# A change to a kernel

A Trainium2 kernel in raw Bass. Each change is traced through the code before it is run; then its result is given, and at the end why.

## The inputs

From the reference program:

~~~python
kernel_name = 'mk_lm_tower_d2_tok_ids768_r4_0a9972'
~~~

The reference program's inputs, by name, type and shape:

~~~text
x: int32 [32, 128]
L0_tok_emb_table: float32 [50257, 192]
L0_tok_ln_gamma: float32 [192]
L0_tok_ln_beta: float32 [192]
L0_attn_w_qkv: float32 [192, 576]
L0_attn_b_qkv: float32 [576]
L0_attn_w_proj: float32 [192, 192]
L0_attn_b_proj: float32 [192]
L0_ffn_Wqk: float32 [192, 384]
L0_ffn_bqk: float32 [384]
L0_ffn_Wv: float32 [3, 192, 64]
L0_ffn_bv: float32 [3, 64]
L0_ffn_conv_w: float32 [64, 1, 3]
L0_ffn_conv_b: float32 [64]
L0_ffn_glob: float32 [4, 64]
L0_ffn_pos_bias: float32 [64, 64]
L0_ffn_Wg1: float32 [192, 32]
L0_ffn_bg1: float32 [32]
L0_ffn_Wg2: float32 [32, 3]
L0_ffn_bg2: float32 [3]
L0_ffn_Wp: float32 [192, 192]
L0_ffn_bp: float32 [192]
L1_attn_ln_w: float32 [192]
L1_attn_w_comp: float32 [192, 128]
L1_attn_w_qkv: float32 [128, 576]
L1_attn_w_reso: float32 [128, 48]
L1_attn_qn_w: float32 [16]
L1_attn_kn_w: float32 [16]
L1_attn_w_outgate: float32 [128, 192]
L1_attn_head_decay: float32 [12]
L1_attn_temperature: float32 [1]
L1_attn_w_proj: float32 [192, 192]
L1_attn_memn_w: float32 [192]
L1_attn_ffn_ln_w: float32 [192]
L1_attn_w1: float32 [192, 512]
L1_attn_w2: float32 [192, 512]
L1_attn_w3: float32 [512, 192]
L1_ffn_ln1_g: float32 [192]
L1_ffn_ln1_b: float32 [192]
L1_ffn_in_proj_w: float32 [576, 192]
L1_ffn_in_proj_b: float32 [576]
L1_ffn_out_proj_w: float32 [192, 192]
L1_ffn_out_proj_b: float32 [192]
L1_ffn_ln2_g: float32 [192]
L1_ffn_ln2_b: float32 [192]
L1_ffn_router_w: float32 [8, 192]
L1_ffn_router_b: float32 [8]
L1_ffn_w1: float32 [8, 192, 768]
L1_ffn_b1: float32 [8, 768]
L1_ffn_w2: float32 [8, 768, 192]
L1_ffn_b2: float32 [8, 192]
~~~

## The kernel

This version passes the check below. Parts that the changes do not touch are left out, as marked.

~~~python
from contextlib import ExitStack
import concourse.bass as bass
import numpy as np
from concourse import mybir
F32 = mybir.dt.float32
BF16 = mybir.dt.bfloat16
I32 = mybir.dt.int32
U32 = mybir.dt.uint32
ALU = mybir.AluOpType
ACT = mybir.ActivationFunctionType
X = mybir.AxisListType.X
RMAX = bass.bass_isa.ReduceOp.max
RADD = bass.bass_isa.ReduceOp.add
P = 128
T = 32
D = 192
# ... lines 17 to 22 left out
TE, HE = 3, 64
LAT, HID = 128, 512
E, FF = 8, 768
FC = FF // P
# ... lines 27 to 30 left out
def per(g, n, k):
    return g * n + k
# ... lines 33 to 45 left out
        return np.eye(P, dtype=np.float32)
# ... lines 47 to 74 left out
def tower(nc, a, out):
    with ExitStack() as ctx:
# ... lines 77 to 80 left out
        bank = [ctx.enter_context(nc.psum_tensor(f"bank{i}", [P, 512], F32)) for i in range(8)]
# ... lines 82 to 426 left out
        def tensor_attn(pe):
# ... lines 428 to 508 left out
            def scores(t):
# ... lines 510 to 512 left out
                for j in range(4):
# ... lines 514 to 516 left out
                    s = slice(32 * j, 32 * j + 32)
# ... lines 518 to 522 left out
            def times_v(t):
# ... lines 524 to 528 left out
                nc.tensor.matmul(ps[:, 0:D], ones_m128[:, :], vq, start=True, stop=False, skip_group_check=True)
                for j in range(4):
                    for k in range(3):
                        head = 4 * k + j
                        mm = nc.tensor.matmul(ps[:, head * DH:(head + 1) * DH], pq[:, (4 * t + j) % 16, k * P:(k + 1) * P],
                                              vq[:, head * DH:(head + 1) * DH], start=False,
                                              stop=(j == 3 and k == 2), skip_group_check=True)
# ... lines 536 to 564 left out
        def scalar_attn(act):
# ... lines 566 to 571 left out
            for g in range(NG):
                for o in range(6):
# ... lines 574 to 577 left out
                    nc.scalar.activation(tq[:, o, :], bank[1 + r % 5][:, :], ACT.Identity, bias=bqk[:, o:o + 1],
# ... lines 579 to 582 left out
            for g in range(NG):
                for u in range(16):
                    act.wait_ge(b_bias, 16 * g + u + 1)
                    for k in range(3):
                        s = bank[u % 4][:, k * P:(k + 1) * P]
                        ins = nc.scalar.activation(s, s, ACT.Exp, bias=nbias[:, u, k:k + 1], scale=col(SS),
# ... lines 589 to 626 left out
        W = Region(R2)
# ... lines 628 to 638 left out
        W = Region(R3)
# ... lines 640 to 646 left out
        WID = D + 2
# ... lines 648 to 662 left out
        loads_f = [
# ... lines 664 to 667 left out
            (fw_p[:, 0, :], AP["L0_ffn_Wp"][0:P, :]), (fw_p[0:HE, 1, :], AP["L0_ffn_Wp"][P:D, :]),
            (fw_p[HE:P, 1, :], AP["L0_ffn_Wp"][P:D, :]),
            (fw_g2, AP["L0_ffn_Wg2"].rearrange("a b -> (a b)").partition_broadcast(P)), (fb_g2, rows("L0_ffn_bg2")),
            (fb_qk[:, 0:1], column("L0_ffn_bqk", 0, P)), (fb_qk[:, 1:2], column("L0_ffn_bqk", D, P)),
            (fb_qk[0:HE, 2:3], column("L0_ffn_bqk", P, HE)), (fb_qk[0:HE, 3:4], column("L0_ffn_bqk", D + P, HE)),
            (fb_qk[HE:P, 2:3], column("L0_ffn_bqk", P, HE)), (fb_qk[HE:P, 3:4], column("L0_ffn_bqk", D + P, HE)),
            (fb_vg[:, 0:D], AP["L0_ffn_bv"].rearrange("e n -> (e n)").partition_broadcast(P)),
            (fb_vg[:, D:VG], rows("L0_ffn_bg1")), (fb_p, rows("L0_ffn_bp")),
            (f_conv[0:HE, :], AP["L0_ffn_conv_w"].rearrange("n a k -> n (a k)")),
            (f_convb[0:HE, :], column("L0_ffn_conv_b", 0, HE)), (f_mask, AP["causal"]),
        ]
        loads_l = [
# ... lines 680 to 684 left out
            (l_fnw[0:HE, 1:2], column("L1_attn_ffn_ln_w", P, HE)), (l_fnw[HE:P, 1:2], column("L1_attn_ffn_ln_w", P, HE)),
# ... lines 686 to 689 left out
        for dst, name in ((lw_1b, "L1_attn_w1"), (lw_2b, "L1_attn_w2")):
            for n in range(2):
                loads_l.append((dst[HE * n:HE * (n + 1), :].rearrange("p (f n) -> p f n", f=2),
# ... lines 693 to 704 left out
        for dst, name in ((x_ln2g, "L1_ffn_ln2_g"), (x_ln2b, "L1_ffn_ln2_b")):
            loads_m += [(dst[:, 0:1], column(name, 0, P)), (dst[0:HE, 1:2], column(name, P, HE)),
                        (dst[HE:P, 1:2], column(name, P, HE))]
# ... lines 708 to 732 left out
        def in_turns(eng, first, second, over=lambda: None):
            with eng.Fori(0, NG) as g:
                alternate(*[first(g, a) for a in streams])
                alternate(*[second(g, a) for a in streams])
                over()
        def in_turns_apart(eng, first, second, over=lambda: None, at_start=lambda: (), at_end=lambda: ()):
            p0, p1 = streams
            alternate(first(0, p0), iter(at_start()))
            over()
            with eng.Fori(0, NG - 1) as g:
                alternate(first(g, p1), second(g, p0))
                alternate(first(g + 1, p0), second(g, p1))
                over()
            alternate(first(NG - 1, p1), second(NG - 1, p0))
            alternate(second(NG - 1, p1), iter(at_end()))
            over()
        def in_turns_routed(eng, first, second, routed, over=lambda: None, at_start=lambda: ()):
            p0, p1 = streams
            alternate(first(0, p0, False), iter(at_start()))
            over()
            alternate(first(0, p1, False), second(0, p0, False))
            alternate(first(1, p0, True), second(0, p1, False))
            over()
            with eng.Fori(1, NG - 1) as g:
                alternate(first(g, p1, True), second(g, p0, True))
                alternate(first(g + 1, p0, True), second(g, p1, True))
                over()
            alternate(first(NG - 1, p1, True), second(NG - 1, p0, True))
# ... lines 761 to 792 left out
        def take_turned(a, b, dst, ready, scale=None, bias=None):
# ... lines 794 to 796 left out
            for c in range(2):
                kw = {} if bias is None else {"bias": bias[0:C, c:c + 1]}
# ... lines 799 to 801 left out
        def turn_doubled(a, src, b, ready):
            for i in range(M):
                w = slice(NM + i * P, NM + (i + 1) * P)
                nc.tensor.transpose(a.bank[b][:, i * P:(i + 1) * P], src[:, i, 0:P], ident[:, :])
                for n in range(2):
                    mm = nc.tensor.matmul(a.bank[b][HE * n:HE * (n + 1), w], src[:, i, P:D], ident[:, :], start=True, stop=True)
# ... lines 808 to 908 left out
        def vector_f_1(v, ch, g, a, f):
# ... lines 910 to 914 left out
            q0 = a.qkT[0:HE, 0, :].rearrange("p (t n) -> p t n", t=M)
            qc = a.qc[0:HE, :].rearrange("p (t n) -> p t n", t=M)
            ch.step(nc.vector.tensor_scalar(qc, q0, f_conv[0:HE, 1:2], f_convb[0:HE, 0:1], ALU.mult, ALU.add))
            ch.step(nc.vector.scalar_tensor_tensor(out=qc[:, :, 1:P], in0=q0[:, :, 0:P - 1], scalar=f_conv[0:HE, 0:1],
                                                   in1=qc[:, :, 1:P], op0=ALU.mult, op1=ALU.add))
            nc.vector.scalar_tensor_tensor(out=qc[:, :, 0:P - 1], in0=q0[:, :, 1:P], scalar=f_conv[0:HE, 2:3],
# ... lines 921 to 934 left out
        def vector_f_2(v, ch, g, a, f):
# ... lines 936 to 949 left out
            for i in range(M):
                v.wait_ge(f.scores, per(g, M, i + 1))
                for b, at in (((0, slice(0, 3, 2)), (1, slice(1, 2))), ((2, slice(0, 1)), (3, slice(1, 3))))[i]:
                    n = 2 if at in (slice(0, 3, 2), slice(1, 3)) else 1
                    ins = nc.vector.scalar_tensor_tensor(
                        out=a.s[:, i, at, :], in0=a.bank[b][:, 0:n * P].rearrange("p (e n) -> p e n", e=n),
                        scalar=HE ** -0.5, in1=f_mask.unsqueeze(1).to_broadcast([P, n, P]), op0=ALU.mult, op1=ALU.add)
# ... lines 957 to 982 left out
        def tensor_f_1(pe, g, a, f):
# ... lines 984 to 986 left out
            product(a, fw_qk, slice(0, P), a.bank[3][:, 0:NM]).then_inc(f.qk_p, 1)
# ... lines 988 to 995 left out
            for o, b in enumerate((P, D + P)):
                for c in range(2):
                    for i in range(M):
                        mm = nc.tensor.matmul(a.bank[1][HE * i:HE * (i + 1), o * P:(o + 1) * P], fw_qk[0:C, c, b:b + HE],
                                              a.xT[0:C, c, i * P:(i + 1) * P], start=(c == 0), stop=(c == 1))
            mm.then_inc(f.qk_p, 1)
            product(a, fw_qk, slice(D, D + P), a.bank[0][:, 0:NM]).then_inc(f.qk_p, 1)
# ... lines 1003 to 1005 left out
            lo, hi = slice(0, HE), slice(HE, P)
            t0, t1 = slice(0, P), slice(P, 2 * P)
# ... lines 1008 to 1015 left out
        def tensor_f_2(pe, g, a, f):
# ... lines 1017 to 1023 left out
            for i in range(M):
                pe.wait_ge(f.turned, per(g, M, i + 1))
                b = a.bank[2 * i + 1]
                for e in range(2):
                    nc.tensor.matmul(b[HE * e:HE * (e + 1), 0:P], a.vv[:, i, e * HE:(e + 1) * HE], a.pt[:, i, e, :], start=True,
                                     stop=True)
                nc.tensor.matmul(b[HE * i:HE * (i + 1), P:2 * P], a.vv[:, i, 2 * HE:D], a.pt[:, i, 2, :], start=True,
                                 stop=True).then_inc(f.y_p, 1)
            for i in range(M):
                half = slice(HE * i, HE * (i + 1))
# ... lines 1034 to 1038 left out
        def scalar_f_1(act, g, a, f):
# ... lines 1040 to 1043 left out
            nc.scalar.activation(a.qkT[:, 0, :], a.bank[3][:, 0:NM], ACT.Identity, bias=fb_qk[:, 0:1]).then_inc(f.qk, 1)
# ... lines 1045 to 1048 left out
            for o in range(2):
                ins = nc.scalar.activation(a.qkT[:, 2 + o, 0:P], a.bank[1][:, o * P:(o + 1) * P], ACT.Identity,
                                           bias=fb_qk[:, 2 + o:3 + o])
            ins.then_inc(f.qk, 1)
            act.wait_ge(f.qk_p, per(g, 3, 3))
            nc.scalar.activation(a.qkT[:, 1, :], a.bank[0][:, 0:NM], ACT.Identity, bias=fb_qk[:, 1:2]).then_inc(f.qk, 1)
        def scalar_f_2(act, g, a, f):
            act.wait_ge(f.gate_in, per(g, 2, 2))
            nc.scalar.activation(a.ge, a.gt, ACT.Exp).then_inc(f.gate_exp, 1)
            for i in range(M):
                act.wait_ge(f.rowmax, per(g, M, i + 1))
                for e in range(TE):
                    s = a.s[:, i, e, :]
                    ins = nc.scalar.activation(s, s, ACT.Exp, bias=a.nm[:, i, e:e + 1], accum_out=a.rsum[:, i, e:e + 1])
# ... lines 1063 to 1068 left out
            for i in range(M):
                act.wait_ge(f.y_p, per(g, M, i + 1))
                half = slice(HE * i, HE * (i + 1))
# ... lines 1072 to 1256 left out
        def vector_l_1(v, ch, g, a, f):
# ... lines 1258 to 1283 left out
            for i in range(M):
                w = slice(384 * i, 384 * i + 384)
# ... lines 1286 to 1291 left out
            for i in range(M):
                v.wait_ge(f.features_exp, per(g, M, i + 1))
                w = slice(384 * i, 384 * i + 384)
# ... lines 1295 to 1357 left out
        def products(pe, g, a, f, i):
# ... lines 1359 to 1362 left out
            for k in range(3):
                for j in range(4):
                    s = slice(32 * j, 32 * j + 32)
# ... lines 1366 to 1381 left out
        def hidden(a, f, p):
            for wa, wb, out in ((lw_1a, lw_1b, slice(0, NM)), (lw_2a, lw_2b, slice(NM, 2 * NM))):
# ... lines 1384 to 1386 left out
                for n in range(2):
                    s = slice(HE * n, HE * (n + 1))
# ... lines 1389 to 1391 left out
        def tensor_l_1(pe, g, a, f):
# ... lines 1393 to 1396 left out
            product(a, lw_comp, slice(0, LAT), a.bank[1][:, 0:NM]).then_inc(f.lat_p, 1)
# ... lines 1398 to 1454 left out
        def scalar_l_1(act, g, a, f):
# ... lines 1456 to 1477 left out
            for i in range(M):
                act.wait_ge(f.features_in, per(g, M, i + 1))
                w = slice(384 * i, 384 * i + 384)
# ... lines 1481 to 1518 left out
        W = Region(R2)
# ... lines 1520 to 1668 left out
        def scores(pe, g, a, f, i, done, turned):
            for k in range(3):
                for j in range(4):
                    sl = slice(32 * j, 32 * j + 32)
# ... lines 1673 to 1676 left out
        def m_features(a, f, n):
            for o in (2 * n, 2 * n + 1):
                mm = product(a, mw_qk, slice(o * P, (o + 1) * P), a.bank[1 + n][:, (o % 2) * NM:(o % 2 + 1) * NM])
# ... lines 1680 to 1756 left out
        def scalar_m_1(act, g, a, f, prev):
            act.wait_ge(f.xT_p, per(g, 1, 1))
            take_turned(a, 0, a.xT, f.xT, scale=m_ln1g, bias=m_ln1b)
            yield
            for n, o in enumerate((4, 5, 0, 1, 2, 3)):
# ... lines 1762 to 1764 left out
                ins = nc.scalar.activation(a.m_qk[:, o, :], a.bank[1 + o // 2][:, (o % 2) * NM:(o % 2 + 1) * NM], ACT.Identity,
                                           bias=mb_qk[:, o:o + 1], **kw)
# ... lines 1767 to 1779 left out
        def scalar_m_2(act, g, a, f, prev):
# ... lines 1781 to 1787 left out
            act.wait_ge(f.T3_p, per(g, 1, 1))
            take_turned(a, 3, a.xT, f.T3, scale=m_ln2g, bias=m_ln2b)
            yield
            act.wait_ge(f.r_lg, per(g, 1, 1))
            nc.scalar.activation(a.r_eg, a.r_lg, ACT.Exp).then_inc(f.r_eg, 1)
        def scalar_routed(act, g, a, f):
            yield
        NR = 2 * P
        NT = NR // P
        NP = T * P // NR
        NX = (2 * T * P + E * (NR - 1)) // NR
        B3 = 3
        assert NX % B3 == 0
        TURNS = NX // B3
        PAIRS = FC // 2
        XR = E * T * P + NR
        xs = nc.dram_tensor("moe_rows_in", (XR, WID), F32).ap()
        acc = nc.dram_tensor("moe_sum", (T * P + NR, D), F32).ap()
        W = Region(R1)
        W0 = Region(R2, R2_used)
        homes = [W0, W, W]
        xw_1a, xw_1b = [h.take(FC * P) for h in homes], [h.take(PAIRS * P) for h in homes]
        xw_2 = [h.take(FC * D).rearrange("p (f n) -> p f n", f=FC) for h in homes]
        x_T, x_in = [chunks2(W.take(2 * NR)) for _ in range(B3)], [h.take(NT * (WID + HE)).rearrange("p (t d) -> p t d", t=NT)
                                                            for h in homes]
        xb_1, xb_2 = [h.take(FC) for h in homes], [h.take(D) for h in homes]
        assert W0.at <= l_at
        W = Region(R3[:, R3_used:])
        x_hid = [W.take(NR) for _ in range(FC)]
        regions = [Region(WK)]
        x_ng, x_end = take(E), take(E)
        x_more, x_steps = take(E * NP).rearrange("p (e n) -> p e n", e=E), take(NP)
        x_which, x_whose = [take(NX * E).rearrange("p (k e) -> p k e", e=E) for _ in range(2)]
        x_ex, x_from, x_row = take(NX), take(NX), take(NX)
        x_exi, x_rowi = take(NX).bitcast(I32), take(NX).bitcast(I32)
        x_y = [take(NT * D).rearrange("p (t d) -> p t d", t=NT) for _ in range(B3)]
        x_z = [take(NT) for _ in range(B3)]
        x_id = [take(NT).bitcast(I32) for _ in range(B3)]
        x_sel_r, x_pos_p, x_read, x_dup, x_turned, x_xT, x_up, x_gelu, x_dn, x_out, x_add, x_end_st, s_zero = [
            sem("x_" + n) for n in ("sel", "pos_p", "read", "dup", "turned", "xT", "up", "gelu", "dn", "out", "add", "end_st",
                                    "zero")]
        x_w, x_x = [[sem(f"x_{n}{b}") for b in range(B3)] for n in ("w", "x")]
        x_sc = [sem(f"x_sc{b}") for b in range(2)]
        def vector_x(v, ch):
            nc.vector.memset(amx[:, :], 0.0).then_inc(x_sel_r, 1)
            v.wait_ge(x_pos_p, 1)
            tot = bank[0][:, 400:400 + E]
            ch.step(nc.vector.tensor_scalar(x_steps, l_cnt[:, 0:NP], NR + 1 / 32, -NR - 3 / 64, ALU.mult, ALU.add))
            ch.step(nc.vector.tensor_tensor(x_more, tot.unsqueeze(2).to_broadcast([P, E, NP]),
                                            x_steps.unsqueeze(1).to_broadcast([P, E, NP]), ALU.is_gt))
            ch.step(nc.vector.tensor_reduce(x_ng, x_more, X, ALU.add))
            ch.step(nc.vector.tensor_copy(x_end, x_ng))
            for e in range(1, E):
                ch.step(nc.vector.tensor_tensor(x_end[:, e:e + 1], x_end[:, e:e + 1], x_end[:, e - 1:e], ALU.add))
            group = l_cnt[:, 0:NX]
            ch.step(nc.vector.tensor_tensor(x_which, group.unsqueeze(2).to_broadcast([P, NX, E]),
                                            x_end.unsqueeze(1).to_broadcast([P, NX, E]), ALU.is_gt))
            ch.step(nc.vector.tensor_reduce(x_ex, x_which, X, ALU.add))
            nc.vector.tensor_scalar(x_from, x_ex, float(E - 1), None, ALU.min)
            ch.step(nc.vector.tensor_tensor(x_whose, x_which, x_ng.unsqueeze(1).to_broadcast([P, NX, E]), ALU.mult))
            nc.vector.tensor_copy(x_exi, x_from)
            ch.step(nc.vector.tensor_reduce(x_row, x_whose, X, ALU.add))
            ch.step(nc.vector.tensor_tensor(x_row, group, x_row, ALU.subtract))
            ch.step(nc.vector.tensor_scalar(x_row, x_row, -1.0, float(NR), ALU.add, ALU.mult))
            ch.step(nc.vector.scalar_tensor_tensor(out=x_row, in0=x_ex, scalar=float(T * P), in1=x_row, op0=ALU.mult, op1=ALU.add))
            ch.step(nc.vector.tensor_scalar(x_row, x_row, float(E * T * P), None, ALU.min))
            nc.vector.tensor_copy(x_rowi, x_row).then_inc(x_read, 1)
            ch.step(nc.vector.memset(amx[:, :], 0.0))
            nc.vector.memset(amx[:, :], 0.0).then_inc(x_out, 1)
            ch.clear()
            def outputs(g, h, first=False):
                if not first:
                    v.wait_ge(x_add, per(g, 32 * B3, 32 * (h - 2)))
                w = lambda t: x_in[h][:, t, 1:2]
                v.wait_ge(x_w[h], per(g, 96, 96))
                for t in range(NT):
                    nc.vector.tensor_scalar(x_y[h][:, t, :], xb_2[h], w(t), None, ALU.mult)
                ch.step(nc.vector.scalar_tensor_tensor(out=x_z[h], in0=x_in[h][:, :, 1], scalar=0.0, in1=r_dump, op0=ALU.is_equal,
                                                       op1=ALU.mult))
                ch.step(nc.vector.tensor_tensor(x_z[h], x_z[h], x_in[h][:, :, 0], ALU.max))
                nc.vector.tensor_copy(x_id[h], x_z[h])
                v.wait_ge(x_dn, per(g, B3, h + 1))
                for t in range(NT):
                    ins = nc.vector.scalar_tensor_tensor(out=x_y[h][:, t, :], in0=bank[4 + t][:, 0:D], scalar=w(t),
                                                         in1=x_y[h][:, t, :], op0=ALU.mult, op1=ALU.add)
                ins.then_inc(x_out, 1)
            def doubled(g, h):
                v.wait_ge(x_x[h], per(g, 16, 16))
                nc.vector.tensor_copy(x_in[h][:, :, WID:WID + HE], x_in[h][:, :, WID - HE:WID]).then_inc(x_dup, 1)
            doubled(0, 0)
            for h in range(B3):
                doubled(*((0, h + 1) if h < B3 - 1 else (1, 0)))
                outputs(0, h, True)
            ch.step(nc.vector.memset(amx[:, :], 0.0))
            ch.clear()
            with v.Fori(1, TURNS - 1) as g:
                for h in range(B3):
                    doubled(*((g, h + 1) if h < B3 - 1 else (g + 1, 0)))
                    outputs(g, h)
                ch.step(nc.vector.memset(amx[:, :], 0.0))
                ch.clear()
            for h in range(B3):
                if h < B3 - 1:
                    doubled(TURNS - 1, h + 1)
                outputs(TURNS - 1, h)
        def pool_x(pool):
            for k in range(NX):
                pool.wait_ge(x_out, k + 2)
                for t in range(NT):
                    pool.indirect_dma_start(out=acc, out_offset=bass.IndirectOffsetOnAxis(
                        ap=x_id[k % B3][:, t:t + 1].bitcast(U32), axis=0), in_=x_y[k % B3][:, t, :], in_offset=None,
                        compute_op=ALU.add).then_inc(x_add, 16)
                pool.wait_ge(x_add, 32 * (k + 1))
        def sync_x(sp):
            def load_weights(g, h):
                e = sp.value_load(x_exi[0:1, bass.ds(g * B3 + h, 1)], min_val=0, max_val=E - 1)
                load_expert(h, bass.ds(e, 1), bass.ds(e * FC, FC))
            def load_expert(h, one, biases):
                w1 = AP["L1_ffn_w1"][one]
                for dst, src in ((xw_1a[h], w1[:, 0:P, :].rearrange("a p n -> p (a n)")),
                                 (xw_1b[h][0:HE], w1[:, P:D, 0:PAIRS * P].rearrange("a p n -> p (a n)")),
                                 (xw_1b[h][HE:P], w1[:, P:D, PAIRS * P:FC * P].rearrange("a p n -> p (a n)")),
                                 (xw_2[h], AP["L1_ffn_w2"][one].rearrange("a (f p) n -> p (a f) n", f=FC)),
                                 (xb_1[h], AP["L1_ffn_b1"][:, biases]),
                                 (xb_2[h], AP["L1_ffn_b2"][one].rearrange("a d -> (a d)").partition_broadcast(P))):
                    sp.dma_start(dst, src, allow_slow_non_contiguous=True).then_inc(x_w[h], 16)
            def load_rows_of(g, h):
                r = sp.value_load(x_rowi[0:1, bass.ds(g * B3 + h, 1)], min_val=0, max_val=E * T * P)
                sp.dma_start(x_in[h][:, :, 0:WID], xs[bass.ds(r, NR), :].rearrange("(t p) d -> p t d", p=P)
                             ).then_inc(x_x[h], 16)
            sp.wait_ge(s_loop, L_ENDS)
            load_expert(0, slice(0, 1), slice(0, FC))
            sp.wait_ge(x_sc[0], 80 * NG)
            sp.wait_ge(x_sc[1], 80 * NG)
            sp.dma_start(x_in[0][:, :, 0:WID], xs[0:NR, :].rearrange("(t p) d -> p t d", p=P)).then_inc(x_x[0], 16)
            sp.wait_ge(x_read, 1)
            for h in range(1, B3):
                load_weights(0, h)
                load_rows_of(0, h)
            with sp.Fori(0, TURNS - 1) as g:
                for h in range(B3):
                    sp.wait_ge(x_out, per(g, B3, h + 2))
                    load_weights(g + 1, h)
                    load_rows_of(g + 1, h)
            sp.wait_ge(x_add, 32 * NX)
# ... lines 1933 to 1938 stand in the diff
            def turn_rows(g, h):
                pe.wait_ge(x_dup, per(g, B3, h + 1))
                for t in range(NT):
                    nc.tensor.transpose(bank[6][:, t * P:(t + 1) * P], x_in[h][:, t, 2:2 + P], ident[:, :])
# ... lines 1943 to 1965 stand in the diff
                if p == 0:
                    pe.wait_ge(x_out, per(g, B3, h + 1))
                for n in range(2):
                    f = p + PAIRS * n
                    for t in range(NT):
                        mm = nc.tensor.matmul(bank[4 + t][:, 0:D], x_hid[f][:, t * P:(t + 1) * P], xw_2[h][:, f, :],
                                              start=(p == 0 and n == 0), stop=(p == PAIRS - 1 and n == 1))
# ... lines 1973 to 1986 stand in the diff
            with pe.Fori(1, TURNS - 1) as g:
                for h in range(B3):
                    group_of(g, h, True)
            for h in range(B3):
                group_of(TURNS - 1, h, h < B3 - 1)
        def scalar_x(act):
            def take_rows(g, h):
                act.wait_ge(x_turned, per(g, B3, h + 1))
                for c in range(2):
                    ins = nc.scalar.activation(x_T[h][:, c, :], bank[6][:, c * NR:(c + 1) * NR], ACT.Identity,
                                               scale=x_ln2g[:, c:c + 1], bias=x_ln2b[:, c:c + 1])
                ins.then_inc(x_xT, 1)
            def group_of(g, h, more):
                for p in range(PAIRS):
# ... lines 2001 to 2011 stand in the diff
                    group_of(g, h, True)
            for h in range(B3):
                group_of(TURNS - 1, h, h < B3 - 1)
        block = ctx.enter_context(nc.Block())
        @block.sync
        def _(sp):
            load(sp, idl[:, :], AP["x"], s_ids)
            load(sp, ident[:, :], AP["identity"])
            load(sp, pos[:, :], AP["positions"], s_rows)
            load(sp, gam[:, :], rows("L0_tok_ln_gamma"), s_rows)
            load(sp, bet[:, :], rows("L0_tok_ln_beta"), s_rows)
            load(sp, bprojb[:, :], rows("L0_attn_b_proj"))
            load(sp, bvb[:, :], AP["L0_attn_b_qkv"][2 * D:3 * D].partition_broadcast(P))
            load(sp, wv32[0:C], halves("L0_attn_w_qkv")[:, :, 2 * D:3 * D])
            load(sp, wp32[0:C], halves("L0_attn_w_proj"))
            sp.wait_ge(s_wfree, 1)
            for c in range(2):
                for qk in range(2):
                    dst = wq32[0:C, c, 384 * qk:384 * qk + 384].rearrange("p (h s) -> p h s", s=32)[:, :, 0:DH]
                    src = AP["L0_attn_w_qkv"][C * c:C * c + C, D * qk:D * qk + D].rearrange("p (h s) -> p h s", s=DH)
                    load(sp, dst, src)
            for o in range(6):
                for j in range(4):
                    at = D * (o // 3) + DH * (4 * (o % 3) + j)
                    load(sp, bqk[32 * j:32 * j + DH, o:o + 1],
                         AP["L0_attn_b_qkv"][at:at + DH].rearrange("(n a) -> n a", a=1))
            load(sp, wtmp[:, 0, 0:3 * P], AP["select"])
            sync_rest(sp)
        @block.vector
        def _(v):
            ch = Chain(v, c_v)
            nc.vector.memset(wq32, 0.0)
            nc.vector.memset(bqk[:, :], 0.0).then_inc(s_wfree, 1)
            nc.vector.memset(mhalf[:, :], -0.5).then_inc(s_const, 1)
            nc.vector.memset(amax[:, :], 0.0)
            nc.vector.memset(ones_m128[:, :], -SHIFT).then_inc(s_const, 1)
            v.wait_ge(s_ids, 16)
            ch.step(nc.vector.transpose(idt[:, :], idl[:, :]))
            for b in range(4):
                ins = nc.vector.tensor_copy(ids[32 * b:32 * b + 32, :], idt[:, 32 * b:32 * b + 32])
            ins.then_inc(s_idx, 1)
            v.wait_ge(s_rows, 16 * 3)
            for k in range(NG + 2):
                if k < NG:
                    vector_embedded(v, ch, k)
                if k == 2:
                    v.wait_ge(s_load, 16 * n_first)
                    nc.vector.tensor_copy(selb[:, :, :], wtmp[:, 0, 0:3 * P].rearrange("p (k n) -> p k n", k=3))
                    nc.vector.tensor_copy(identb[:, :], ident[:, :]).then_inc(s_const, 1)
                    vector_weight_tops(v, ch)
                if 1 <= k <= NG:
                    vector_normed(v, ch, k - 1)
                if k >= 2:
                    ch.step(vector_topped(v, k - 2))
                if k == 2:
                    vector_weights(v, ch)
            ch.clear()
            vector_attn(v, ch)
        @block.gpsimd
        def _(pool):
            nc.gpsimd.memset(pt, 0.0).then_inc(b_resid, 1)
            nc.gpsimd.memset(zeros[:, :], 0.0).then_inc(s_pad, 1)
            pool.wait_ge(s_idx, 1)
            def gather(t):
                pool.indirect_dma_start(out=resid[:, t * D:(t + 1) * D], out_offset=None,
                                        in_=AP["L0_tok_emb_table"],
                                        in_offset=bass.IndirectOffsetOnAxis(ap=ids[:, t:t + 1].bitcast(U32), axis=0)
                                        ).then_inc(s_gather[t // G % 3], 16)
            for t in range(2 * G):
                gather(t)
            pool.wait_ge(s_const, 1)
            for k in range(NG + 1):
                if k < NG - 2:
                    gather((k + 2) * G)
                    gather((k + 2) * G + 1)
                if k < NG:
                    pool.wait_ge(n1_var, k + 1)
                    nc.gpsimd.tensor_tensor(rs2[:, k % 2, :], ve2[:, k % 2, :], mhalf[:, 0:G], ALU.pow).then_inc(n1_rstd, 1)
                if k < NG - 2:
                    gather((k + 2) * G + 2)
# ... lines 2092 to 2104 left out
        def _(act):
            for g in range(NG):
                act.wait_ge(n2_shift, g + 1)
                for i in range(G):
                    ins = nc.scalar.activation(rows_of(R3, g)[:, i, :], rows_of(resid, g)[:, i, :], ACT.Identity,
                                               bias=shift2[:, g % 2, i:i + 1], scale=rs2[:, 2 + g % 2, i:i + 1])
# ... lines 2111 to 2134 left out
~~~

## The check

Each version is built for the chip and then run in the instruction-level simulator with its race detector on. The run must end, and the outputs must be finite and agree with the reference within bounds. A version can fail by a data race, a semaphore race, a deadlock, NaN or inf, wrong values, a read of memory that it has not written, or a refusal by the build. The simulator fills memory that was never written with NaN and refuses most reads of bytes that still belong to an earlier tile.

## Change 1, to the kernel above

~~~diff
--- before.py
+++ after.py
@@ -1933,6 +1933,8 @@
             flat = lambda x: x.rearrange("r d -> (r d)").rearrange("(p n) -> p n", p=P)
             sp.dma_start(flat(out.rearrange("t p d -> (t p) d")), flat(acc[0:T * P, :])).then_inc(x_end_st, 16)
             sp.wait_ge(x_end_st, 16)
+        def hidden_at(p, n):
+            return bank[(0, 2, 0)[p] + n][:, (0, 0, NR)[p]:(NR, NR, 2 * NR)[p]]
         def tensor_x(pe):
             pe.wait_ge(x_sel_r, 1)
             nc.tensor.matmul(bank[0][:, 400:400 + E], r_ones, r_run, start=True, stop=True).then_inc(x_pos_p, 1)
@@ -1943,23 +1945,21 @@
                     mm = nc.tensor.transpose(bank[6][:, NR + t * P:NR + (t + 1) * P],
                                              x_in[h][:, t, 2 + P:2 + 2 * P], ident[:, :])
                 mm.then_inc(x_turned, 1)
-            def up(g, h, p, first=False):
-                if p == 0:
-                    pe.wait_ge(x_xT, per(g, B3, h + 1))
-                    pe.wait_ge(x_w[h], per(g, 96, 96))
-                    if h > 0 or not first:
-                        pe.wait_ge(x_gelu, per(g, B3 * PAIRS, h * PAIRS))
-                elif p == 2:
-                    pe.wait_ge(x_gelu, per(g, B3 * PAIRS, h * PAIRS + 1))
-                b = (0, 2, 0)[p]
+            def up_rests(g, h, first=False):
+                pe.wait_ge(x_xT, per(g, B3, h + 1))
+                pe.wait_ge(x_w[h], per(g, 96, 96))
+                if h > 0 or not first:
+                    pe.wait_ge(x_gelu, per(g, B3 * PAIRS, h * PAIRS))
+                for p in range(PAIRS):
+                    for n in range(2):
+                        s = slice(HE * n, HE * (n + 1))
+                        nc.tensor.matmul(hidden_at(p, n), xw_1b[h][s, p * P:(p + 1) * P], x_T[h][s, 1, :], start=(p != 1),
+                                         stop=False, skip_group_check=True)
+            def up(h, p):
                 for n in range(2):
                     q = p + PAIRS * n
-                    nc.tensor.matmul(bank[b + n][:, 0:NR], xw_1a[h][:, q * P:(q + 1) * P], x_T[h][:, 0, :], start=True,
-                                     stop=False)
-                for n in range(2):
-                    s = slice(HE * n, HE * (n + 1))
-                    mm = nc.tensor.matmul(bank[b + n][:, 0:NR], xw_1b[h][s, p * P:(p + 1) * P], x_T[h][s, 1, :], start=False,
-                                          stop=True)
+                    mm = nc.tensor.matmul(hidden_at(p, n), xw_1a[h][:, q * P:(q + 1) * P], x_T[h][:, 0, :], start=False,
+                                          stop=True, skip_group_check=True)
                 mm.then_inc(x_up, 1)
             def down(g, h, p):
                 pe.wait_ge(x_gelu, per(g, B3 * PAIRS, h * PAIRS + p + 1))
@@ -1973,14 +1973,13 @@
                 if p == PAIRS - 1:
                     mm.then_inc(x_dn, 1)
             def group_of(g, h, more, first=False):
-                up(g, h, 0, first)
-                up(g, h, 1)
+                up_rests(g, h, first)
+                for p in range(PAIRS):
+                    up(h, p)
                 if more:
                     turn_rows(*((g, h + 1) if h < B3 - 1 else (g + 1, 0)))
-                down(g, h, 0)
-                up(g, h, 2)
-                down(g, h, 1)
-                down(g, h, 2)
+                for p in range(PAIRS):
+                    down(g, h, p)
             turn_rows(0, 0)
             for h in range(B3):
                 group_of(0, h, True, True)
@@ -2001,11 +2000,10 @@
                     act.wait_ge(x_up, per(g, B3 * PAIRS, h * PAIRS + p + 1))
                     for n in range(2):
                         q = p + PAIRS * n
-                        ins = nc.scalar.activation(x_hid[q], bank[(0, 2, 0)[p] + n][:, 0:NR], ACT.Gelu,
-                                                   bias=xb_1[h][:, q:q + 1])
+                        ins = nc.scalar.activation(x_hid[q], hidden_at(p, n), ACT.Gelu, bias=xb_1[h][:, q:q + 1])
                     ins.then_inc(x_gelu, 1)
-                    if p == 1 and more:
-                        take_rows(*((g, h + 1) if h < B3 - 1 else (g + 1, 0)))
+                if more:
+                    take_rows(*((g, h + 1) if h < B3 - 1 else (g + 1, 0)))
             take_rows(0, 0)
             with act.Fori(0, TURNS - 1) as g:
                 for h in range(B3):
~~~

### Trace

1. The diff, hunk by hunk.
   - Hunk 1 adds `hidden_at(p, n)`: banks 0/1 columns 0:NR for p=0, banks 2/3 columns 0:NR for p=1, banks 0/1 columns NR:2*NR for p=2.
   - Hunk 2 splits `up` into `up_rests`, with six K=64 matmuls over `xw_1b` and `x_T[h][s, 1, :]` and `start=(p != 1)`, and `up(h, p)`, with K=128 matmuls and `start=False, stop=True`. The wait on `x_gelu` for p == 2 goes away.
   - Hunk 3 reorders `group_of` on the tensor queue: rests, ups 0-2, `turn_rows`, downs 0-2.
   - Hunk 4 makes the gelu read `hidden_at(p, n)` and moves `take_rows` after all three gelu pairs.

2. Shapes. NR = 256, so 2*NR = 512 columns of fp32 = 2048 bytes, exactly one bank. p=2 takes 256:512 of banks 0 and 1. `xw_1b[h][s, p*P:(p+1)*P]` has 64 partitions and 128 columns; PAIRS*P = 384 holds p=2. `x_T[h][s, 1, :]` is 64 by 256 on the same partitions. `xw_1a[:, q*P:(q+1)*P]` with q = p + 3n reaches 5, and FC*P = 768 holds it. Each output covers 128 partitions by 256 columns in one bank. The operands are legal.

3. Who writes the second chunk? For n=1 the lower weights come from `xw_1b[h][HE:P]`, loaded from `w1[:, P:D, PAIRS*P:FC*P]`. The other half of `x_T` chunk 1 comes from the doubled columns that `x_dup` announces. `x_xT` and `x_w[h]` at per(g, 96, 96) are both waited in `up_rests`, and `up` follows on the same queue, so the operands are ready.

4. Written-bits for p=0 and p=2. The Trainium skill's PSUM page says that a first matmul with the start flag clears the bits of its whole 2 KiB bank over the quadrants it writes, leaving the data, and that a later matmul without the flag overwrites where a bit is clear. Group (0,0), bank 0:
   - Rest p=0, n=0: start=True. All bits of bank 0 clear; columns 0:256 written, their bits set.
   - Rest p=2, n=0: start=(2 != 1)=True. All bits of bank 0 clear again, columns 0:256 included; columns 256:512 written and set.
   - `up(h, 0)`, n=0: start=False on columns 0:256. The bits are clear, so it overwrites. The K=64 partial sum for q=0 is lost.
   - `up(h, 2)`, n=0: columns 256:512 have set bits, so it adds correctly.
   Bank 1 does the same to q=3. Hidden chunks 0 and 3 therefore lack the last 64 of 192 input features in every group. The output M is 128, so all four quadrants are cleared and no partition escapes.

5. Written-bits for p=1. Rest p=1 runs with start=(1 != 1)=False on bank 2 and bank 3, and `up(h, 1)` is start=False too. Does any other matmul of this phase clear those banks? The prefix total uses bank 0, the transposes bank 6, down banks 4 and 5. None does. Group (0,0) either adds onto old data or overwrites, depending on the bits left by the earlier phase. Whichever it is, the bits are set afterwards. Group (0,1) adds its products to group (0,0)'s sums. NX = (2*4096 + 8*255)//256 = 39 and TURNS = 13. A middle trip g=6, h=0 has 18 earlier groups summed in; the last, g=12, h=2, has 38. The Gelu then reads wrong preactivations for q=1 and q=4.

6. Do the wrong values stay finite? Sums of 39 products of ordinary magnitude stay far from fp32 overflow, and Gelu of a finite input is finite. What banks 2 and 3 held before lies partly in left-out lines; the printed m and attention uses of those banks store matmul results or exponentials in them. No printed line puts NaN there.

7. Does the removed p == 2 wait expose bytes? Before, p=2 reused columns 0:256, so the wait on `x_gelu` protected them. Now the columns are disjoint. But after `up(h, 0)` increments `x_up`, the scalar engine reads bank 0 and bank 1 while the tensor queue runs `up(h, 1)` and then `up(h, 2)` into the same two banks with no wait. The skill says that two engines in one bank and quadrant at once raise a collision even at disjoint columns. Nothing printed orders gelu 0 before `up(h, 2)`. Whether they meet depends on timing: two fp32 matmuls of 256 columns lie between, against two ACTIVATEs of 256 elements. The possibility is real, though not present on every schedule.

8. Reuse across groups. `up_rests` waits x_gelu to per(g, 9, 3h), meaning all three pairs of every earlier group, so banks 0-3 have been read before they are rewritten. `x_hid` is rewritten by gelu only after `x_up` of the next group, which sits behind the previous downs on a queue whose matmuls complete in program order. The total in bank[0] columns 400:408 is now inside p=2's range. `vector_x` reads it before `doubled(0, 0)`, whose `x_dup` leads through `x_turned` and `x_xT` to `up_rests`. That one closes.

9. Progress. The tensor queue issues ups 0-2, so `x_up` reaches 3 without scalar help. `turn_rows` waits `x_dup`, which `doubled` gives before `outputs` waits `x_dn`. The downs wait `x_gelu` 1, 2, 3, and all gelus precede `take_rows` on the scalar queue. `take_rows` needs `x_turned`, issued before the downs. The next `up_rests` needs `x_xT`. In the last group more=False on both sides. No cycle appears. Bank 6 is rewritten only after `x_xT` was waited by `up_rests`.

10. Row tiles. n=0 uses partitions 0:64 into banks 0 or 2, and n=1 uses 64:128 into banks 1 or 3. The two row tiles never share a bank.

11. Weighing. Steps 4 and 5 are certain on every schedule: two hidden chunks lose a third of their inputs, and two more carry sums from earlier groups. These feed `acc` and the output. Step 7 is a possible bank conflict dependent on timing, so it ranks second. The forecast is finite outputs well off the reference.

Verdict before the run: it gives wrong values (chance of passing: 2 in 100).

### Result

The version failed with a data race.

~~~text
PsumBankConflict: PSUM bank conflict (core 0): Activation READ(bank0) and the earlier PE WRITE(bank0) both use PSUM bank 0, partitions 0-31, and nothing orders them: the earlier instruction is PE instruction #6590 and engine Activation is only synchronized with PE instructions through #6587.
Prior Instruction I-9787 :  PE Matmult out=[dt.float32@bank0_set+256:[[512, 128], [1, 256]]] in=[dt.float32@R1_set+4608:[[12288, 128], [1, 256]], dt.float32@R2_set+2124:[[9216, 128], [1, 128]]] start_tensor_calc=False stop_tensor_calc=True tile_size=(128, 128) tile_position=(0, 0) 
Current Instruction I-12046 : ACT Activation wait:S[x_up]>=R[Activation_tmp_12043] out=[dt.float32@R3_set+2762:[[6144, 128], [1, 256]]] in=[dt.float32@bank0_set:[[512, 128], [1, 256]], dt.float32@R2_set+4688:[[9216, 128], [1, 1]], 1, 0] func=ActivationFunctionType.Gelu 
~~~

## Trying a fix

Step 7: PE #6590, `up(h, 2)` writing `bank0_set+256`, is unordered against gelu 0 reading bank0; Activation is synchronized only through #6587, `up(h, 0)`'s last matmul. The dropped `x_gelu` wait must return. Steps 4 and 5 name the flag slip: `start` belongs to p 0 and 1.

~~~diff
--- before.py
+++ after.py
@@ -1954,7 +1954,9 @@
                     for n in range(2):
                         s = slice(HE * n, HE * (n + 1))
-                        nc.tensor.matmul(hidden_at(p, n), xw_1b[h][s, p * P:(p + 1) * P], x_T[h][s, 1, :], start=(p != 1),
+                        nc.tensor.matmul(hidden_at(p, n), xw_1b[h][s, p * P:(p + 1) * P], x_T[h][s, 1, :], start=(p != 2),
                                          stop=False, skip_group_check=True)
-            def up(h, p):
+            def up(g, h, p):
+                if p == 2:
+                    pe.wait_ge(x_gelu, per(g, B3 * PAIRS, h * PAIRS + 1))
                 for n in range(2):
                     q = p + PAIRS * n
@@ -1976,5 +1978,5 @@
                 up_rests(g, h, first)
                 for p in range(PAIRS):
-                    up(h, p)
+                    up(g, h, p)
                 if more:
                     turn_rows(*((g, h + 1) if h < B3 - 1 else (g + 1, 0)))
~~~

Gelu 0 needs only the first `x_up`, so the restored wait closes the conflict without a cycle; later rests already wait for all gelus. With `start=(p != 2)`, each bank is cleared once per group, and the p=2 rest overwrites cleared columns without touching p=0's bits. The six hoisted rests and the consecutive downs stay. The remaining risk is an ordering in the left-out lines, or a second fault which the stopped run hid. Chance of passing: 92 in 100.

The patched version passed the check.

The run confirms that the patched version passes the check; it was not run on a chip. The restored wait cures the conflict. It gives up the overlap of gelu 0 with `up(h, 2)`, while the six hoisted rests and the consecutive downs stay. The wait and `start=(p != 2)` were tested together, so neither hunk is proven alone.

## Why change 1 failed

The deciding rule is the one that step 7 takes from the Trainium skill's PSUM page: two engines may not use one bank and quadrant unordered, even at disjoint columns. Before the change, `down(g, h, 0)`, issued ahead of `up(g, h, 2)`, and `elif p == 2: pe.wait_ge(x_gelu, per(g, B3 * PAIRS, h * PAIRS + 1))` both waited for gelu 0, and either supplied the order; the change dropped the one wait and moved the other behind `up(h, 2)`.

A chip is exposed too: overlapping accesses raise an error and colliding reads mostly return wrong data. Overlap depends on timing, and the actual timing was not run.

The trace in hindsight. Step 7 found this exact pair: "Nothing printed orders gelu 0 before `up(h, 2)`". The error is its closing, "though not present on every schedule", and step 11's ranking of the conflict second. Both assumed that the check needs the accesses to overlap in time. The race detector asks only whether an ordering exists, and the result counts this bank conflict as a data race. The missing wait is fixed in program text, so the report is certain, and the detector meets it during the run, before outputs are compared.

Steps 4 and 5 are sound by the PSUM page's written-bits rule, but their numeric effect was never observed: the first run stopped before comparing outputs, and the patched version mends the flag together with the wait. The counts 39, 18 and 38 recount correctly.

To carry over. When two engines use one PSUM bank and quadrant, look for an ordering between every access of the one and every access of the other, whichever columns they touch. Packing two accumulators into one bank adds such pairs. If an ordering is missing, rank the conflict ahead of wrong values, because this check reports the missing order during the run.
